# A change to a kernel

A Trainium2 kernel in raw Bass. Each change is traced through the code before it is run; then its result is given, and at the end why.

## The reference

~~~python
import numpy as np
import jax
import jax.numpy as jnp
def _softmax(x, axis=-1):
    return jax.nn.softmax(x, axis=axis)
def _gelu(x):
    return jax.nn.gelu(x, approximate=True)
def _silu(x):
    return jax.nn.silu(x)
def _sigmoid(x):
    return jax.nn.sigmoid(x)
def _layernorm(x, axis=-1, eps=1e-05):
    m = jnp.mean(x, axis=axis, keepdims=True)
    v = jnp.var(x, axis=axis, keepdims=True)
    return (x - m) / jnp.sqrt(v + eps)
def _scatter_add(tgt, idx, src, axis=0):
    return tgt.at[idx].add(src)
def _segment_sum(src, seg, n):
    return jax.ops.segment_sum(src, seg, n)
kernel_name = 'mk_cond_resid_d1_seqx_r8_a8d91d'
def setup_inputs(seed: int=0):
    np.random.seed(seed)
    _w = jnp.asarray
    def _rec_inputs():
        import jax
        import jax.numpy as jnp
        _rk = jax.random.key(seed)
        x = -0.000125 + 0.9999 * jax.random.normal(jax.random.fold_in(_rk, 1), (128, 32, 512), jnp.float32)
        _lenS = 32 - jax.random.randint(jax.random.fold_in(_rk, 7), (128,), 0, max(1, 32 // 4) + 1, jnp.int32)
        _lenS2 = 32 - jax.random.randint(jax.random.fold_in(_rk, 8), (128,), 0, max(1, 32 // 4) + 1, jnp.int32)
        itok_B_3_7 = jax.random.randint(jax.random.fold_in(_rk, 11), (128,), 3, 8, jnp.int32)
        return (x, itok_B_3_7)
    x, itok_B_3_7 = _rec_inputs()
    def _L0_cond_setup():
        import jax, jax.numpy as jnp
        import numpy as np
        MAX_LORAS, OUT, IN = (8, 512, 512)
        B, S = (4, 256)
        key = jax.random.key(seed)
        k1, k2, k3 = jax.random.split(key, 3)
        x = jax.random.normal(k1, (B, S, IN), dtype=jnp.float32)
        weight = jax.random.normal(k2, (MAX_LORAS, OUT, IN), dtype=jnp.float32) * 0.02
        adapter_ids = jax.random.randint(k3, (B,), 0, MAX_LORAS, dtype=jnp.int32)
        return {'x': x, 'weight': weight, 'adapter_ids': adapter_ids}
    _L0_cond_all = _L0_cond_setup()
    _L0_cond_in = {k: v for k, v in _L0_cond_all.items() if k in ('weight',)}
    del _L0_cond_all
    return {'x': x, 'itok_B_3_7': itok_B_3_7, 'L0_cond_weight': _L0_cond_in['weight']}
def reference(x, itok_B_3_7, L0_cond_weight):
    import jax
    import jax.numpy as jnp
    def _L0_cond_ref(x, weight, adapter_ids):
        import jax, jax.numpy as jnp
        import numpy as np
        MAX_LORAS, OUT, IN = (8, 512, 512)
        B, S = (4, 256)
        w = weight[adapter_ids]
        return jnp.einsum('bsi,boi->bso', x, w)
    x = x + _L0_cond_ref(x, L0_cond_weight, itok_B_3_7)
    return x
_drawn_inputs = setup_inputs
def setup_inputs(seed=0):
    import zlib
    import numpy as np
    out = dict(_drawn_inputs(seed))
    spreads = {}
    factors = {}
    for name, (base, spread) in spreads.items():
        noise = np.random.default_rng([zlib.crc32(name.encode()), seed]).standard_normal(out[name].shape)
        drawn = base * np.exp(spread * noise) if base else spread * noise
        out[name] = jnp.asarray(drawn.astype(out[name].dtype))
    for name, factor in factors.items():
        out[name] = (out[name] * factor).astype(out[name].dtype)
    return out
~~~

## The kernel

This version passes the check below. Lines that stand in the diff are not repeated here, as marked.

~~~python
from contextlib import ExitStack
import numpy as np
import concourse.bass as bass
from concourse import mybir
from concourse.alu_op_type import AluOpType as ALU
B, S, D, ADAPTERS = 128, 32, 512, 8
P = 128
# ... lines 8 to 34 stand in the diff
            return ctx.enter_context(nc.sbuf_tensor(name, shape, dt))
        def ps(name, shape, dt):
            return ctx.enter_context(nc.psum_tensor(name, shape, dt))
        def sem(name):
# ... lines 39 to 59 stand in the diff
        ids_i = sb("ids_i", [P, 1], i32)
        is_own = sb("is_own", [P, ADAPTERS], bf16)
        tiles_i = sb("tiles_i", [P, ADAPTERS], i32)
        key = sb("key", [P, ADAPTERS], f32)
        sorted_key = sb("sorted_key", [1, ADAPTERS], i32)
        masked = sb("masked", [P, ADAPTERS], f32)
        own_key = sb("own_key", [P, 1], f32)
        own_rank = sb("own_rank", [P, 1], f32)
# ... lines 68 to 148 stand in the diff
                nc.gpsimd.iota(out_, pattern, base=base, channel_multiplier=per_partition,
                               allow_small_or_imprecise_dtypes=True).then_inc(constants_ready, 1)
            nc.gpsimd.memset(ones[:, :], 1.0).then_inc(constants_ready, 1)
            iota(adapter_no[:, :], [[1, ADAPTERS]], 0, 0)
# ... lines 153 to 246 stand in the diff
            def link(ins):
# ... lines 248 to 269 stand in the diff
            link(nc.vector.tensor_tensor_reduce(out=key[:, :], in0=masked[:, :], in1=tiles_i[:, :], scale=float(SEQS),
                                                scalar=0.0, op0=ALU.mult, op1=ALU.add, accum_out=start_slot[:, 0:1]))
            link(nc.vector.tensor_tensor_reduce(out=key[:, :], in0=earlier_own, in1=is_own[:, :], scale=1.0,
                                                scalar=start_slot[:, 0:1], op0=ALU.mult, op1=ALU.add,
                                                accum_out=slot[:, 0:1]))
# ... lines 275 to 353 stand in the diff
            pe.wait_ge(own_ready, 1)
            nc.tensor.matmul(counts, ones[:, :], is_own[:, :], start=True, stop=True)
# ... lines 356 to 432 stand in the diff
~~~

## The check

Each version is built for the chip and then run in the instruction-level simulator with its race detector on. The run must end, and the outputs must be finite and agree with the reference within bounds. A version can fail by a data race, a semaphore race, a deadlock, NaN or inf, wrong values, a read of memory that it has not written, or a refusal by the build. The simulator fills memory that was never written with NaN and refuses most reads of bytes that still belong to an earlier tile.

## Change 1, to the kernel above

~~~diff
--- before.py
+++ after.py
@@ -8,27 +8,25 @@
 SEQS = P // S
 MIN_TILES = B // SEQS
 MAX_TILES = (B + ADAPTERS * (SEQS - 1)) // SEQS
-UNROLL = 4
-AHEAD = UNROLL
-TABLE = MAX_TILES + AHEAD
+SLOTS = SEQS * MAX_TILES
 CHUNKS = D // P
-Q = 32
-KG = P // Q
-HALVES = 2
-HO = D // HALVES
-QUARTERS = 4
-W_ROUNDS = ADAPTERS - 1
-WARM_UP = 38
-CREDIT = 4
+X_BUFS = 6
+XT_BUFS = 3
+W_BUFS = 3
+OUT_BUFS = 4
+ROUND = MIN_TILES // ADAPTERS
+SP_STORES_FROM = MIN_TILES - ROUND
+FIRST_SLOTS = 4 * SEQS
+WARM_UP = 30
 NO_ROW = B * S
+NO_SEQ = B
 KEY = ADAPTERS
 MAX_KEY = MIN_TILES * KEY + ADAPTERS - 1
-def routed_adapter_kernel(nc, x, ids, weight, out):
+def routed_adapter_kernel(nc, x_t, ids, w_t, out):
     f32, f32r, bf16, i32 = (mybir.dt.float32, mybir.dt.float32r, mybir.dt.bfloat16, mybir.dt.int32)
     COPY = mybir.ActivationFunctionType.Copy
-    x_rows = x.rearrange("b s d -> (b s) d")
+    SP_ENGINE = mybir.EngineType.SP
     out_rows = out.rearrange("b s d -> (b s) d")
-    weight_v = weight.rearrange("a (h m o) (k i) -> a h k o m i", h=HALVES, o=Q, k=KG)
     ctx = ExitStack()
     with ctx:
         def sb(name, shape, dt):
@@ -39,21 +37,20 @@
             return ctx.enter_context(nc.semaphore(name))
         w_hi = sb("w_hi", [P, ADAPTERS, CHUNKS, D], f32r)
         w_lo = sb("w_lo", [P, ADAPTERS, CHUNKS, D], f32r)
-        w_raw = [sb(f"w_raw{h}", [P, HO // Q, P], f32) for h in range(HALVES)]
-        x_tile = [sb(f"x_tile{s}", [P, D], f32) for s in range(UNROLL)]
-        out_tile = [sb(f"out_tile{s}", [P, D], f32) for s in range(UNROLL)]
-        xt_hi = [sb(f"xt_hi{s}", [P, CHUNKS, P], f32r) for s in range(2)]
-        xt_lo = [sb(f"xt_lo{s}", [P, CHUNKS, P], f32r) for s in range(2)]
-        row_of = sb("row_of", [P, TABLE], i32)
-        row_now = [sb(f"row_now{s}", [P, 2], i32) for s in range(UNROLL)]
-        rank_of_tile = sb("rank_of_tile", [1, TABLE], i32)
-        adapter_of_rank = sb("adapter_of_rank", [1, ADAPTERS], i32)
+        w_raw = [sb(f"w_raw{n}", [P, CHUNKS, D], f32) for n in range(W_BUFS)]
+        x_raw = [sb(f"x_raw{n}", [P, SEQS, CHUNKS, S], f32) for n in range(X_BUFS)]
+        xt_hi = [sb(f"xt_hi{n}", [P, CHUNKS, SEQS, S], f32r) for n in range(XT_BUFS)]
+        xt_lo = [sb(f"xt_lo{n}", [P, CHUNKS, SEQS, S], f32r) for n in range(XT_BUFS)]
+        out_tile = [sb(f"out_tile{n}", [P, D], f32) for n in range(OUT_BUFS)]
+        row_of = sb("row_of", [P, MAX_TILES], i32)
+        seq_of = sb("seq_of", [1, SLOTS], i32)
+        rank_of_tile = sb("rank_of_tile", [1, MAX_TILES], i32)
         tile_count = sb("tile_count", [1, 1], i32)
-        identity = sb("identity", [P, P], f32)
+        identity = sb("identity", [P, CHUNKS, P], f32)
         earlier = sb("earlier", [P, P], bf16)
         ones = sb("ones", [P, P], bf16)
         adapter_no = sb("adapter_no", [P, ADAPTERS], f32)
-        slot_no = sb("slot_no", [P, SEQS * TABLE], f32)
+        slot_no = sb("slot_no", [P, SLOTS], f32)
         seq_off = sb("seq_off", [P, P], bf16)
         row_in_seq = sb("row_in_seq", [P, 1], i32)
         row_base = sb("row_base", [P, 1], f32)
@@ -68,81 +65,107 @@
         own_rank_b = sb("own_rank_b", [P, 1], bf16)
         start_slot = sb("start_slot", [P, 1], f32)
         slot = sb("slot", [P, 1], f32)
-        in_slot = sb("in_slot", [P, SEQS * TABLE], bf16)
+        in_slot = sb("in_slot", [P, SLOTS], bf16)
         tiles_f = sb("tiles_f", [1, 1], f32)
         warm = sb("warm", [1, 1], f32)
-        xt_ps = [ps(f"xt_ps{s}", [P, CHUNKS, P], f32) for s in range(2)]
-        w_ps = [ps(f"w_ps{s}", [P, 2, HO], f32) for s in range(2)]
-        out_ps = [ps(f"out_ps{s}", [P, D], f32) for s in range(UNROLL)]
-        w0_ps = [out_ps[0][:, :], out_ps[1][:, :], w_ps[0][:, :, :].rearrange("p c o -> p (c o)"),
-                 w_ps[1][:, :, :].rearrange("p c o -> p (c o)")]
-        route_ps = out_ps[UNROLL - 1]
-        earlier_own = route_ps[:, 0:ADAPTERS]
-        counts = route_ps[:, ADAPTERS:2 * ADAPTERS]
-        seq_of_slot = route_ps[:, 2 * ADAPTERS:2 * ADAPTERS + SEQS * TABLE]
-        rank_sums = out_ps[UNROLL - 2][0:1, 0:TABLE]
+        out_ps = [ps(f"out_ps{n}", [P, D], f32) for n in range(OUT_BUFS)]
+        count_ps = ps("count_ps", [P, 2, ADAPTERS], f32)
+        slot_ps = ps("slot_ps", [P, SLOTS], f32)
+        rank_ps = ps("rank_ps", [1, MAX_TILES], f32)
+        warm_ps = ps("warm_ps", [P, P], f32)
+        counts, earlier_own = count_ps[:, 0, :], count_ps[:, 1, :]
         ids_loaded = sem("ids_loaded")
         constants_ready = sem("constants_ready")
-        buffers_clean = sem("buffers_clean")
+        identity_clean = sem("identity_clean")
         own_ready = sem("own_ready")
         counts_ready = sem("counts_ready")
         ranks_ready = sem("ranks_ready")
         slots_ready = sem("slots_ready")
         slots_summed = sem("slots_summed")
+        seqs_ready = sem("seqs_ready")
         rows_ready = sem("rows_ready")
         tables_ready = sem("tables_ready")
         route_step = sem("route_step")
-        row_copied = sem("row_copied")
-        x_loaded = [sem(f"x_loaded{s}") for s in range(UNROLL)]
-        stored = [sem(f"stored{s}") for s in range(UNROLL)]
-        rank_0_loaded = sem("rank_0_loaded")
-        w_loaded = [sem(f"w_loaded{h}") for h in range(HALVES)]
-        xt_ready = sem("xt_ready")
-        hi_ready = sem("hi_ready")
-        lo_ready = sem("lo_ready")
-        product_ready = sem("product_ready")
-        out_added = sem("out_added")
-        w_turned = sem("w_turned")
+        x_loaded = [sem(f"x_loaded{n}") for n in range(X_BUFS)]
+        w0_loaded = [sem(f"w0_loaded{c}") for c in range(CHUNKS)]
+        w_loaded = [sem(f"w_loaded{n}") for n in range(W_BUFS)]
+        x_hi_ready = sem("x_hi_ready")
+        x_lo_ready = sem("x_lo_ready")
+        w_plus_one = sem("w_plus_one")
         w_hi_ready = sem("w_hi_ready")
         w_lo_ready = sem("w_lo_ready")
-        def done(n):
-            return n + CREDIT
-        def load_rank_0(eng, blocks):
+        product_ready = sem("product_ready")
+        out_copied = sem("out_copied")
+        stored = [sem(f"stored{n}") for n in range(OUT_BUFS)]
+        tail_stored = [sem(f"tail_stored{n}") for n in range(OUT_BUFS)]
+        CONSTANTS = {"ones": 1, "adapter_no": 2, "earlier": 3, "slot_no": 4, "seq_off": 5, "row_in_seq": 6, "identity": 7}
+        def load_rank_0(eng, chunks):
             a = eng.value_load(sorted_key[0:1, 0:1], min_val=0, max_val=MAX_KEY) & (KEY - 1)
-            for n in blocks:
-                eng.dma_start(out_tile[n][:, :], weight[bass.ds(a, 1), n * P:(n + 1) * P, :].rearrange("a o i -> (a o) i")
-                              ).then_inc(rank_0_loaded, 16)
-        CONSTANTS = {"ones": 1, "adapter_no": 2, "earlier": 3, "slot_no": 4, "seq_off": 5, "row_in_seq": 6, "identity": 7}
-        def quarter(w, j, n):
-            u, h = n // 2, n % 2
-            at = w[:, bass.ds(j, 1), 2 * u:2 * u + 2, h * HO:(h + 1) * HO]
-            return at.rearrange("p a c o -> p (a c) o")
+            for c in chunks:
+                eng.dma_start(w_raw[0][:, c, :], w_t[bass.ds(a, 1), :, c, :].rearrange("a p o -> (a p) o")
+                              ).then_inc(w0_loaded[c], 16)
+        def wait_w_loaded(eng, rank, c):
+            if rank == 0:
+                eng.wait_ge(w0_loaded[c], 16)
+            else:
+                loads_into_buffer = rank // W_BUFS + (rank % W_BUFS != 0)
+                eng.wait_ge(w_loaded[rank % W_BUFS], 16 * loads_into_buffer)
+        def weight_steps(t):
+            rank, c = (t - 1) // CHUNKS + 1, (t - 1) % CHUNKS
+            return [(rank, c)] if 1 <= rank < ADAPTERS and t >= 1 else []
+        def conditional(eng, t, tiles):
+            return eng.If(tiles > t)
         block = ctx.enter_context(nc.Block())
         @block.sync
         def _(sp):
             sp.dma_start(ids_i[:, :], ids.rearrange("(b o) -> b o", o=1)).then_inc(ids_loaded, 16)
-            for s in (xt_ready, hi_ready, lo_ready, product_ready, out_added, w_turned, w_hi_ready, w_lo_ready):
-                sp.sem_inc(s, CREDIT)
             sp.wait_ge(ranks_ready, 1)
             load_rank_0(sp, (0, 1))
-            def load_half(h, a, its_key):
-                for k in range(KG):
-                    sp.dma_start(w_raw[h][Q * k:Q * k + Q, :, :],
-                                 weight_v[bass.ds(a, 1), h, k, :, :, :].rearrange("a o m i -> (a o) m i"),
-                                 cond=None if its_key is None else its_key >= KEY).then_inc(w_loaded[h], 16)
-            def adapter(j):
-                return sp.value_load(adapter_of_rank[0:1, bass.ds(j, 1)], min_val=0, max_val=ADAPTERS - 1)
-            sp.wait_ge(ranks_ready, 2)
-            sp.wait_ge(rows_ready, 2)
-            second = adapter(1)
-            for h in range(HALVES):
-                load_half(h, second, None)
-            with sp.Fori(2, ADAPTERS) as j:
-                a = adapter(j)
-                its_key = sp.value_load(sorted_key[0:1, bass.ds(j, 1)], min_val=0, max_val=MAX_KEY)
-                for h in range(HALVES):
-                    sp.wait_ge(w_turned, done(j * QUARTERS - QUARTERS + 3 + h))
-                    load_half(h, a, its_key)
+            def seqs(t):
+                _, values = nc.values_load_multi_w_load_instructions(
+                    seq_of[0:1, SEQS * t:SEQS * t + SEQS], engines=[SP_ENGINE], min_val=0, max_val=NO_SEQ)
+                return values
+            def load_x(t):
+                n = t % X_BUFS
+                if t >= X_BUFS:
+                    sp.wait_ge(x_lo_ready, t - X_BUFS + 1)
+                for m, b in enumerate(seqs(t)):
+                    sp.dma_start(x_raw[n][:, m, :, :], x_t[bass.ds(b, 1), :, :, :].rearrange("b p c r -> (b p) c r")
+                                 ).then_inc(x_loaded[n], 16)
+            def store(t):
+                n = t % OUT_BUFS
+                values = seqs(t)
+                sp.wait_ge(out_copied, t + 1)
+                for m, b in enumerate(values):
+                    sp.dma_start(out[bass.ds(b, 1), :, :].rearrange("b s d -> (b s) d"),
+                                 out_tile[n][S * m:S * m + S, :]).then_inc(tail_stored[n], 16)
+            sp.wait_ge(seqs_ready, 1)
+            for t in range(FIRST_SLOTS // SEQS):
+                load_x(t)
+            sp.wait_ge(seqs_ready, 2)
+            sp.wait_ge(tables_ready, 1)
+            for t in range(FIRST_SLOTS // SEQS, MIN_TILES - X_BUFS):
+                load_x(t)
+            tiles = sp.value_load(tile_count[0:1, 0:1], min_val=MIN_TILES, max_val=MAX_TILES)
+            for t in range(MIN_TILES - X_BUFS, MAX_TILES):
+                if t < MIN_TILES:
+                    load_x(t)
+                if t < MIN_TILES and t >= SP_STORES_FROM:
+                    pass
+            for t in range(SP_STORES_FROM, MAX_TILES):
+                if MIN_TILES <= t + ROUND < MAX_TILES:
+                    with conditional(sp, t + ROUND, tiles):
+                        load_x(t + ROUND)
+                if t < MIN_TILES:
+                    store(t)
+                else:
+                    with conditional(sp, t, tiles):
+                        store(t)
+            for t in range(MIN_TILES - OUT_BUFS, MIN_TILES):
+                sp.wait_ge(tail_stored[t % OUT_BUFS], 16 * SEQS * ((t - SP_STORES_FROM) // OUT_BUFS + 1))
+            for t in range(MIN_TILES, MAX_TILES):
+                with conditional(sp, t, tiles):
+                    sp.wait_ge(tail_stored[t % OUT_BUFS], 16 * SEQS * ((t - SP_STORES_FROM) // OUT_BUFS + 1))
         @block.gpsimd
         def _(pool):
             def iota(out_, pattern, base, per_partition):
@@ -153,94 +176,80 @@
             pool.wait_ge(constants_ready, CONSTANTS["ones"])
             nc.gpsimd.affine_select(out=earlier[:, :], in_=ones[:, :], compare_op=ALU.is_ge, fill=0.0,
                                     base=-1, pattern=[[1, P]], channel_multiplier=-1).then_inc(constants_ready, 1)
-            iota(slot_no[:, :], [[1, SEQS * TABLE]], 0, 0)
+            iota(slot_no[:, :], [[1, SLOTS]], 0, 0)
             iota(seq_off[:, :], [[0, P]], -B, 1)
             nc.gpsimd.iota(row_in_seq[:, :], [[0, 1]], base=0, channel_multiplier=1).then_inc(constants_ready, 1)
-            nc.gpsimd.memset(identity[:, :], 0.0).then_inc(row_copied, 1)
-            pool.wait_ge(row_copied, 1)
-            nc.gpsimd.affine_select(out=identity[:, :], in_=identity[:, :], compare_op=ALU.not_equal, fill=1.0,
-                                    base=0, pattern=[[-1, P]], channel_multiplier=1).then_inc(constants_ready, 1)
-            def gather(s, rows):
+            nc.gpsimd.memset(identity[:, :, :], 0.0).then_inc(identity_clean, 1)
+            pool.wait_ge(identity_clean, 1)
+            nc.gpsimd.affine_select(out=identity[:, :, :], in_=identity[:, :, :], compare_op=ALU.not_equal, fill=1.0,
+                                    base=0, pattern=[[0, CHUNKS], [-1, P]], channel_multiplier=1).then_inc(constants_ready, 1)
+            pool.wait_ge(rows_ready, 1)
+            for t in range(SP_STORES_FROM):
+                n = t % OUT_BUFS
+                pool.wait_ge(out_copied, t + 1)
                 nc.gpsimd.indirect_dma_start(
-                    out=x_tile[s][:, :], out_offset=None, in_=x_rows,
-                    in_offset=bass.IndirectOffsetOnAxis(ap=rows, axis=0),
-                    bounds_check=NO_ROW - 1, oob_is_err=False).then_inc(x_loaded[s], 16)
-            def scatter(s, rows):
-                nc.gpsimd.indirect_dma_start(
-                    out=out_rows, out_offset=bass.IndirectOffsetOnAxis(ap=rows, axis=0),
-                    in_=out_tile[s][:, :], in_offset=None,
-                    bounds_check=NO_ROW - 1, oob_is_err=False).then_inc(stored[s], 16)
-            def take_rows(t, s, round_no):
-                if not (isinstance(round_no, int) and round_no == 0):
-                    pool.wait_ge(stored[s], 16 * round_no)
-                nc.gpsimd.tensor_copy(row_now[s][:, :], row_of[:, bass.ds(t, 2, AHEAD)]).then_inc(row_copied, 1)
-            for s in (2, 3):
-                nc.gpsimd.memset(x_tile[s][:, :], 0.0).then_inc(buffers_clean, 1)
-            pool.wait_ge(rows_ready, 1)
-            pool.wait_ge(buffers_clean, UNROLL)
-            for s in range(UNROLL):
-                gather(s, row_of[:, s:s + 1])
-            pool.wait_ge(rows_ready, 2)
-            take_rows(0, 0, 0)
-            def start_step(t, s, round_no):
-                pool.wait_ge(out_added, done(t + 1))
-                pool.wait_ge(row_copied, t + 2)
-                if not (isinstance(t, int) and t + 1 == MAX_TILES):
-                    take_rows(t + 1, (s + 1) % UNROLL, round_no + (s + 1) // UNROLL)
-            def round_of_steps(r):
-                for s in range(UNROLL):
-                    start_step(r * UNROLL + s, s, r)
-                    gather(s, row_now[s][:, 1:2])
-                    scatter(s, row_now[s][:, 0:1])
-            round_of_steps(0)
-            with pool.Fori(1, W_ROUNDS) as r:
-                round_of_steps(r)
-            tiles = pool.value_load(tile_count[0:1, 0:1], min_val=MIN_TILES, max_val=MAX_TILES)
-            def last_step(t):
-                s = t % UNROLL
-                start_step(t, s, t // UNROLL)
-                if t + AHEAD < MAX_TILES:
-                    with pool.If(tiles > t + AHEAD):
-                        gather(s, row_now[s][:, 1:2])
-                scatter(s, row_now[s][:, 0:1])
-            for t in range(W_ROUNDS * UNROLL, MIN_TILES):
-                last_step(t)
-            for t in range(MIN_TILES, MAX_TILES):
-                with pool.If(tiles > t):
-                    last_step(t)
-            for s in range(UNROLL):
-                pool.wait_ge(stored[s], 16 * ((tiles + (UNROLL - 1 - s)) >> 2))
+                    out=out_rows, out_offset=bass.IndirectOffsetOnAxis(ap=row_of[:, t:t + 1], axis=0),
+                    in_=out_tile[n][:, :], in_offset=None,
+                    bounds_check=NO_ROW - 1, oob_is_err=False).then_inc(stored[n], 16)
+            for n in range(OUT_BUFS):
+                pool.wait_ge(stored[n], 16 * (SP_STORES_FROM // OUT_BUFS))
         @block.scalar
         def _(act):
             act.wait_ge(constants_ready, CONSTANTS["ones"])
             nc.scalar.activation(warm[:, :], ones[0:1, 0:1], COPY)
             act.wait_ge(ranks_ready, 1)
             load_rank_0(act, (2, 3))
-            def split_x(t, s):
-                act.wait_ge(xt_ready, done(t + 1))
-                act.wait_ge(product_ready, done(t - 1))
-                nc.scalar.activation(xt_hi[s % 2][:, :, :], xt_ps[s % 2][:, :, :], COPY).then_inc(hi_ready, 1)
-            def split_weight(j, n):
-                act.wait_ge(w_turned, done(j * QUARTERS + n + 1))
-                nc.scalar.activation(quarter(w_hi, j, n), w_ps[n % 2][:, :, :], COPY).then_inc(w_hi_ready, 1)
-            def split_rank_0(c):
-                act.wait_ge(w_turned, done(c + 1))
-                nc.scalar.activation(w_hi[:, 0, c, :], w0_ps[c], COPY).then_inc(w_hi_ready, 1)
-            split_rank_0(0)
-            split_x(0, 0)
-            split_rank_0(1)
-            split_rank_0(2)
-            split_rank_0(3)
-            with act.Fori(0, W_ROUNDS) as r:
-                for s in range(UNROLL):
-                    split_x(r * UNROLL + s + 1, s + 1)
-                    split_weight(r + 1, s)
-            for t in range(W_ROUNDS * UNROLL + 1, MIN_TILES):
-                split_x(t, t)
+            def load_rank(j):
+                n = j % W_BUFS
+                k = act.value_load(sorted_key[0:1, j:j + 1], min_val=0, max_val=MAX_KEY)
+                if j >= W_BUFS:
+                    act.wait_ge(w_lo_ready, (j - W_BUFS) * CHUNKS + CHUNKS)
+                act.dma_start(w_raw[n][:, :, :], w_t[bass.ds(k & (KEY - 1), 1), :, :, :].rearrange("a p c o -> (a p) c o"),
+                              cond=k >= KEY, max_dma_last_dim=4 * D).then_inc(w_loaded[n], 16)
+            def split_x(t):
+                act.wait_ge(x_loaded[t % X_BUFS], 16 * SEQS * (t // X_BUFS + 1))
+                if t >= XT_BUFS:
+                    act.wait_ge(product_ready, t - XT_BUFS + 1)
+                nc.scalar.activation(xt_hi[t % XT_BUFS][:, :, :, :],
+                                     x_raw[t % X_BUFS][:, :, :, :].rearrange("p m c r -> p c m r"),
+                                     COPY).then_inc(x_hi_ready, 1)
+            def split_weight(j, c):
+                act.wait_ge(w_plus_one, j + CHUNKS if j else c + 1)
+                nc.scalar.activation(w_hi[:, j, c, :], w_raw[j % W_BUFS][:, c, :], COPY).then_inc(w_hi_ready, 1)
+            def copy_out(t):
+                n = t % OUT_BUFS
+                act.wait_ge(product_ready, t + 1)
+                before = t - OUT_BUFS
+                if 0 <= before < SP_STORES_FROM:
+                    act.wait_ge(stored[n], 16 * (before // OUT_BUFS + 1))
+                elif before >= SP_STORES_FROM:
+                    act.wait_ge(tail_stored[n], 16 * SEQS * ((before - SP_STORES_FROM) // OUT_BUFS + 1))
+                nc.scalar.activation(out_tile[n][:, :], out_ps[n][:, :], COPY).then_inc(out_copied, 1)
+            split_weight(0, 0)
+            split_weight(0, 1)
+            split_x(0)
+            split_weight(0, 2)
+            split_weight(0, 3)
+            load_rank(1)
+            split_x(1)
+            load_rank(2)
+            for t in range(MIN_TILES - 2):
+                split_x(t + 2)
+                for j, c in weight_steps(t):
+                    split_weight(j, c)
+                copy_out(t)
+                if t % ROUND == 0 and t // ROUND + 2 < ADAPTERS and t:
+                    load_rank(t // ROUND + 2)
             tiles = act.value_load(tile_count[0:1, 0:1], min_val=MIN_TILES, max_val=MAX_TILES)
-            for t in range(MIN_TILES, MAX_TILES):
-                with act.If(tiles > t):
-                    split_x(t, t)
+            for t in range(MIN_TILES - 2, MAX_TILES):
+                if t + 2 < MAX_TILES:
+                    with conditional(act, t + 2, tiles):
+                        split_x(t + 2)
+                if t < MIN_TILES:
+                    copy_out(t)
+                else:
+                    with conditional(act, t, tiles):
+                        copy_out(t)
         @block.vector
         def _(dve):
             steps = [0]
@@ -248,22 +257,16 @@
                 steps[0] += 1
                 ins.then_inc(route_step, 1)
                 dve.wait_ge(route_step, steps[0])
-            for s in (0, 1):
-                nc.vector.memset(x_tile[s][:, :], 0.0).then_inc(buffers_clean, 1)
-            dve.wait_ge(ids_loaded, 16)
-            dve.wait_ge(constants_ready, CONSTANTS["adapter_no"])
-            nc.vector.tensor_scalar(is_own[:, :], adapter_no[:, :], ids_i[:, 0:1], None, ALU.is_equal).then_inc(own_ready, 1)
             dve.wait_ge(constants_ready, CONSTANTS["row_in_seq"])
             link(nc.vector.tensor_scalar(row_in_seq[:, :], row_in_seq[:, :], S - 1, None, ALU.bitwise_and))
             link(nc.vector.tensor_scalar(row_base[:, :], row_in_seq[:, :], float(NO_ROW), None, ALU.add))
+            dve.wait_ge(ids_loaded, 16)
+            nc.vector.tensor_scalar(is_own[:, :], adapter_no[:, :], ids_i[:, 0:1], None, ALU.is_equal).then_inc(own_ready, 1)
             dve.wait_ge(counts_ready, 1)
             link(nc.vector.tensor_scalar(tiles_i[:, :], counts, 1.0 / SEQS, 0.375, ALU.mult, ALU.add))
             link(nc.vector.scalar_tensor_tensor(out=key[:, :], in0=tiles_i[:, :], scalar=float(KEY),
                                                 in1=adapter_no[:, :], op0=ALU.mult, op1=ALU.add))
             nc.vector.max(sorted_key[0:1, :], key[0:1, :]).then_inc(ranks_ready, 1)
-            dve.wait_ge(ranks_ready, 1)
-            nc.vector.tensor_scalar(adapter_of_rank[0:1, :], sorted_key[0:1, :], KEY - 1, None,
-                                    ALU.bitwise_and).then_inc(ranks_ready, 1)
             link(nc.vector.tensor_tensor_reduce(out=masked[:, :], in0=key[:, :], in1=is_own[:, :], scale=1.0,
                                                 scalar=0.0, op0=ALU.mult, op1=ALU.add, accum_out=own_key[:, 0:1]))
             link(nc.vector.tensor_scalar(masked[:, :], key[:, :], own_key[:, 0:1], None, ALU.is_gt))
@@ -275,79 +278,56 @@
             nc.vector.tensor_scalar(in_slot[:, :], slot_no[:, :], slot[:, 0:1], None, ALU.is_equal).then_inc(slots_ready, 1)
             link(nc.vector.tensor_reduce(out=own_rank[:, :], in_=masked[:, :], axis=mybir.AxisListType.X, op=ALU.add))
             nc.vector.tensor_copy(own_rank_b[:, :], own_rank[:, :]).then_inc(slots_ready, 1)
+            dve.wait_ge(slots_summed, 1)
+            for columns in (slice(0, FIRST_SLOTS), slice(FIRST_SLOTS, SLOTS)):
+                nc.vector.tensor_scalar(seq_of[0:1, columns], slot_ps[0:1, columns], float(NO_SEQ), None,
+                                        ALU.add).then_inc(seqs_ready, 1)
             link(nc.vector.tensor_reduce(out=tiles_f[0:1, :], in_=tiles_i[0:1, :], axis=mybir.AxisListType.X, op=ALU.add))
             nc.vector.tensor_copy(tile_count[0:1, :], tiles_f[0:1, :]).then_inc(tables_ready, 1)
-            dve.wait_ge(slots_summed, 1)
-            by_place = seq_of_slot.rearrange("p (t m) -> p m t", m=SEQS)
-            for columns in (slice(0, AHEAD), slice(AHEAD, TABLE)):
-                for m in range(SEQS):
-                    rows = slice(S * m, S * m + S)
-                    last = nc.vector.tensor_scalar(row_of[rows, columns], by_place[rows, m, columns], float(S),
-                                                   row_base[rows, 0:1], ALU.mult, ALU.add)
-                last.then_inc(rows_ready, 1)
             dve.wait_ge(slots_summed, 2)
-            nc.vector.tensor_copy(rank_of_tile[0:1, :], rank_sums).then_inc(tables_ready, 1)
-            def split_x(t, s):
-                dve.wait_ge(hi_ready, done(t + 1))
-                nc.vector.tensor_tensor(xt_lo[s % 2][:, :, :], xt_ps[s % 2][:, :, :],
-                                        xt_hi[s % 2][:, :, :].bitcast(f32), ALU.subtract).then_inc(lo_ready, 1)
-            def turn_weight(j, n):
-                u, h = n // 2, n % 2
-                dve.wait_ge(w_loaded[h], j * (16 * KG))
-                dve.wait_ge(w_lo_ready, done(j * QUARTERS + n - 1))
-                nc.vector.transpose(
-                    w_ps[n % 2][:, :, :].rearrange("p c (m o) -> p c m o", o=Q),
-                    w_raw[h][:, :, :].rearrange("p m (q c) -> p c m q", c=CHUNKS)[:, 2 * u:2 * u + 2, :, :]
-                ).then_inc(w_turned, 1)
-            def split_weight(j, n):
-                dve.wait_ge(w_hi_ready, done(j * QUARTERS + n + 1))
-                nc.vector.tensor_tensor(quarter(w_lo, j, n), w_ps[n % 2][:, :, :], quarter(w_hi, j, n).bitcast(f32),
+            nc.vector.tensor_copy(rank_of_tile[0:1, :], rank_ps[0:1, :]).then_inc(tables_ready, 1)
+            def add_one(j, chunks):
+                diagonal = w_raw[j % W_BUFS][:, :, :].rearrange("p c (k o) -> p (c k) o", o=P)[
+                    :, chunks.start * (CHUNKS + 1):(chunks.stop - 1) * (CHUNKS + 1) + 1:CHUNKS + 1, :]
+                for c in range(chunks.start, chunks.stop):
+                    wait_w_loaded(dve, j, c)
+                nc.vector.tensor_tensor(diagonal, diagonal, identity[:, chunks, :], ALU.add).then_inc(w_plus_one, 1)
+            def split_weight(j, c):
+                dve.wait_ge(w_hi_ready, j * CHUNKS + c + 1)
+                nc.vector.tensor_tensor(w_lo[:, j, c, :], w_raw[j % W_BUFS][:, c, :], w_hi[:, j, c, :].bitcast(f32),
                                         ALU.subtract).then_inc(w_lo_ready, 1)
-            def add_x(t, s, round_no):
-                dve.wait_ge(product_ready, done(t + 1))
-                if not (isinstance(round_no, int) and round_no == 0):
-                    dve.wait_ge(stored[s], round_no * 16)
-                nc.vector.tensor_tensor(out_tile[s][:, :], out_ps[s][:, :], x_tile[s][:, :],
-                                        ALU.add).then_inc(out_added, 1)
-            def split_rank_0(c):
-                dve.wait_ge(w_hi_ready, done(c + 1))
-                nc.vector.tensor_tensor(w_lo[:, 0, c, :], w0_ps[c], w_hi[:, 0, c, :].bitcast(f32),
-                                        ALU.subtract).then_inc(w_lo_ready, 1)
-            split_rank_0(0)
-            split_x(0, 0)
-            split_rank_0(1)
-            split_rank_0(2)
-            split_rank_0(3)
-            def round_of_steps(r):
-                for s in range(UNROLL):
-                    if isinstance(r, int) and s == 0:
-                        split_x(1, 1)
-                        turn_weight(1, 0)
-                    else:
-                        turn_weight(r + 1, s)
-                        split_x(r * UNROLL + s + 1, s + 1)
-                    if isinstance(r, int) and s == 0:
-                        add_x(0, 0, 0)
-                        split_weight(1, 0)
-                    else:
-                        split_weight(r + 1, s)
-                        add_x(r * UNROLL + s, s, r)
-            round_of_steps(0)
-            with dve.Fori(1, W_ROUNDS) as r:
-                round_of_steps(r)
+            def split_x(t):
+                dve.wait_ge(x_hi_ready, t + 1)
+                nc.vector.tensor_tensor(xt_lo[t % XT_BUFS][:, :, :, :],
+                                        x_raw[t % X_BUFS][:, :, :, :].rearrange("p m c r -> p c m r"),
+                                        xt_hi[t % XT_BUFS][:, :, :, :].bitcast(f32), ALU.subtract).then_inc(x_lo_ready, 1)
+            dve.wait_ge(constants_ready, CONSTANTS["identity"])
+            add_one(0, slice(0, 1))
+            add_one(0, slice(1, 2))
+            split_weight(0, 0)
+            split_x(0)
+            add_one(0, slice(2, 3))
+            split_weight(0, 1)
+            add_one(0, slice(3, 4))
+            split_weight(0, 2)
+            split_weight(0, 3)
+            by_place = slot_ps[:, :].rearrange("p (t m) -> p m t", m=SEQS)
+            for m in range(SEQS):
+                rows = slice(S * m, S * m + S)
+                last = nc.vector.tensor_scalar(row_of[rows, :], by_place[rows, m, :], float(S),
+                                               row_base[rows, 0:1], ALU.mult, ALU.add)
+            last.then_inc(rows_ready, 1)
+            split_x(1)
+            for t in range(MIN_TILES - 2):
+                split_x(t + 2)
+                for j, c in weight_steps(t):
+                    if c == 0:
+                        add_one(j, slice(0, CHUNKS))
+                    split_weight(j, c)
             tiles = dve.value_load(tile_count[0:1, 0:1], min_val=MIN_TILES, max_val=MAX_TILES)
-            def last_step(t):
-                if t + 1 < MIN_TILES:
-                    split_x(t + 1, t + 1)
-                elif t + 1 < MAX_TILES:
-                    with dve.If(tiles > t + 1):
-                        split_x(t + 1, t + 1)
-                add_x(t, t % UNROLL, t // UNROLL)
-            for t in range(W_ROUNDS * UNROLL, MIN_TILES):
-                last_step(t)
             for t in range(MIN_TILES, MAX_TILES):
-                with dve.If(tiles > t):
-                    last_step(t)
+                with conditional(dve, t, tiles):
+                    split_x(t)
         @block.tensor
         def _(pe):
             pe.wait_ge(constants_ready, CONSTANTS["earlier"])
@@ -356,77 +336,50 @@
             nc.tensor.matmul(earlier_own, earlier[:, :], is_own[:, :], start=True, stop=True).then_inc(counts_ready, 1)
             pe.wait_ge(constants_ready, CONSTANTS["seq_off"])
             pe.wait_ge(slots_ready, 1)
-            nc.tensor.matmul(seq_of_slot, seq_off[:, :], in_slot[:, :], start=True, stop=True).then_inc(slots_summed, 1)
+            nc.tensor.matmul(slot_ps[:, :], seq_off[:, :], in_slot[:, :], start=True, stop=True).then_inc(slots_summed, 1)
             pe.wait_ge(slots_ready, 2)
-            nc.tensor.matmul(rank_sums, own_rank_b[:, :], in_slot[:, :].rearrange("b (t m) -> b m t", m=SEQS)[:, 0, :],
+            nc.tensor.matmul(rank_ps[0:1, :], own_rank_b[:, :], in_slot[:, :].rearrange("b (t m) -> b m t", m=SEQS)[:, 0, :],
                              start=True, stop=True).then_inc(slots_summed, 1)
             for _ in range(WARM_UP):
-                nc.tensor.matmul(out_ps[0][:, 0:P], ones[:, :], earlier[:, :], start=True, stop=True)
-            def transpose_x(t, s, round_no):
-                pe.wait_ge(x_loaded[s], round_no * 16 + 16)
-                pe.wait_ge(lo_ready, done(t - 1))
-                rows = x_tile[s][:, :].rearrange("r (j c) -> r c j", c=CHUNKS)
+                nc.tensor.matmul(warm_ps[:, :], ones[:, :], earlier[:, :], start=True, stop=True)
+            def multiply(t, rank):
+                n, k = t % OUT_BUFS, t % XT_BUFS
+                pe.wait_ge(x_lo_ready, t + 1)
+                if t >= OUT_BUFS:
+                    pe.wait_ge(out_copied, t - OUT_BUFS + 1)
+                if t:
+                    pe.wait_ge(w_lo_ready, rank * CHUNKS + CHUNKS)
                 for c in range(CHUNKS):
-                    last = nc.tensor.transpose(xt_ps[s % 2][:, c, :], rows[:, c, :], identity[:, :])
-                last.then_inc(xt_ready, 1)
-            def multiply(t, s, rank):
-                pe.wait_ge(lo_ready, done(t + 1))
-                pe.wait_ge(out_added, done(t - 3))
-                for c in range(CHUNKS):
-                    if isinstance(rank, int):
-                        pe.wait_ge(w_lo_ready, done(c + 1))
-                    elif c % 2 == 0:
-                        pe.wait_ge(w_lo_ready, done(rank * QUARTERS + c + 2))
-                    for n, (left, right) in enumerate(((xt_hi, w_hi), (xt_lo, w_hi), (xt_hi, w_lo))):
-                        last = nc.tensor.matmul(out_ps[s][:, :], left[s % 2][:, c, :],
+                    if t == 0:
+                        pe.wait_ge(w_lo_ready, c + 1)
+                    for i, (left, right) in enumerate(((xt_hi, w_hi), (xt_hi, w_lo), (xt_lo, w_hi))):
+                        last = nc.tensor.matmul(out_ps[n][:, :], left[k][:, c, :, :].rearrange("p m r -> p (m r)"),
                                                 right[:, bass.ds(rank, 1), c, :].rearrange("p a o -> p (a o)"),
-                                                start=(c == 0 and n == 0), stop=(c == CHUNKS - 1 and n == 2))
+                                                start=(c == 0 and i == 0), stop=(c == CHUNKS - 1 and i == 2))
                 last.then_inc(product_ready, 1)
             def rank_of(t):
-                return pe.value_load(rank_of_tile[0:1, bass.ds(t, 1)], min_val=0, max_val=ADAPTERS - 1)
-            pe.wait_ge(constants_ready, CONSTANTS["identity"])
-            pe.wait_ge(rank_0_loaded, 16 * CHUNKS)
-            for c in range(CHUNKS):
-                for n in range(D // P):
-                    rows = out_tile[n][:, :].rearrange("o (j c) -> o c j", c=CHUNKS)
-                    last = nc.tensor.transpose(w0_ps[c][:, n * P:(n + 1) * P], rows[:, c, :], identity[:, :])
-                last.then_inc(w_turned, 1)
-                if c == 0:
-                    transpose_x(0, 0, 0)
+                return pe.value_load(rank_of_tile[0:1, t:t + 1], min_val=0, max_val=ADAPTERS - 1)
+            multiply(0, 0)
             pe.wait_ge(tables_ready, 2)
-            def round_of_steps(r):
-                for s in range(UNROLL):
-                    t = r * UNROLL + s
-                    rank = 0 if isinstance(t, int) and t == 0 else rank_of(t)
-                    transpose_x(t + 1, (s + 1) % UNROLL, r + (s + 1) // UNROLL)
-                    multiply(t, s, rank)
-            round_of_steps(0)
-            with pe.Fori(1, W_ROUNDS) as r:
-                round_of_steps(r)
+            for t in range(1, MIN_TILES):
+                multiply(t, rank_of(t))
             tiles = pe.value_load(tile_count[0:1, 0:1], min_val=MIN_TILES, max_val=MAX_TILES)
-            def last_step(t):
-                rank = rank_of(t)
-                if t + 1 < MIN_TILES:
-                    transpose_x(t + 1, (t + 1) % UNROLL, (t + 1) // UNROLL)
-                elif t + 1 < MAX_TILES:
-                    with pe.If(tiles > t + 1):
-                        transpose_x(t + 1, (t + 1) % UNROLL, (t + 1) // UNROLL)
-                multiply(t, t % UNROLL, rank)
-            for t in range(W_ROUNDS * UNROLL, MIN_TILES):
-                last_step(t)
             for t in range(MIN_TILES, MAX_TILES):
-                with pe.If(tiles > t):
-                    last_step(t)
+                with conditional(pe, t, tiles):
+                    multiply(t, rank_of(t))
 def kernel(**inputs):
     import concourse.bacc as bacc
     from concourse.bass_utils import run_bass_kernel_spmd
+    x = np.asarray(inputs["x"])
+    weight = np.asarray(inputs["L0_cond_weight"])
+    x_t = np.zeros((B + 1, P, CHUNKS, S), x.dtype)
+    x_t[:B] = x.reshape(B, S, CHUNKS, P).transpose(0, 3, 2, 1)
+    w_t = np.ascontiguousarray(weight.reshape(ADAPTERS, D, CHUNKS, P).transpose(0, 3, 2, 1))
+    arrays = {"in_x": x_t, "in_ids": np.ascontiguousarray(inputs["itok_B_3_7"]), "in_weight": w_t}
     nc = bacc.Bacc("TRN2", target_bir_lowering=False, num_devices=1)
-    arrays, args = {}, []
-    for name in ("x", "itok_B_3_7", "L0_cond_weight"):
-        a = np.ascontiguousarray(inputs[name])
-        arrays[f"in_{name}"] = a
-        args.append(nc.dram_tensor(f"in_{name}", a.shape, mybir.dt.from_np(a.dtype), kind="ExternalInput").ap())
-    out = nc.dram_tensor("out", (B, S, D), mybir.dt.float32, kind="ExternalOutput").ap()
+    args = [nc.dram_tensor(name, a.shape, mybir.dt.from_np(a.dtype), kind="ExternalInput").ap()
+            for name, a in arrays.items()]
+    out = nc.dram_tensor("out", (B + 1, S, D), mybir.dt.float32, kind="ExternalOutput").ap()
     routed_adapter_kernel(nc, *args, out)
     result = run_bass_kernel_spmd(nc, [arrays], core_ids=[0])
-    return result.results[0]["out"]
+    return np.asarray(result.results[0]["out"])[:B]
~~~

### Trace

1. Hunks in order.
- Constants: SEQS=4, MIN_TILES=32, MAX_TILES=(128+24)//4=38, SLOTS=152, ROUND=4, SP_STORES_FROM=28, FIRST_SLOTS=16, NO_SEQ=128. CREDIT is removed.
- Signature: host-transposed `x_t`, `w_t`.
- SBUF: `w_raw`×3, `x_raw`×6, `xt_hi/lo`×3, `out_tile`×4, `seq_of`, a 3-D `identity`.
- PSUM: `out_ps`×4, `count_ps`, `slot_ps`, `rank_ps`, `warm_ps`. New semaphores. SP loads x per sequence and stores tiles 28 onward.
- Pool: keeps the constants and scatters tiles 0..27. ACT: weight loads, hi splits, `copy_out`.
- DVE head: reordered; the wait `ranks_ready, 1` and `adapter_of_rank` are removed.
- DVE tail: `seq_of`, `add_one`, lo splits, `row_of` moved later.
- PE: no transposes, unrolled `multiply`. Host: x and out get a 129th row.

2. Space. Per partition: `w_hi`+`w_lo` 2×64 KiB=128, `w_raw` 24, `x_raw` 12, `xt` 12, `out_tile` 8, `identity` 2. That is 186 KiB plus about 2.5 KiB of tables, against about 208 usable. PSUM holds eight tensors, each within 2 KiB, so at most eight banks. Both fit.

3. The two matmuls into `count_ps`. Each has start and stop, and nothing accumulates, so the second start clears bits, not data. DVE reads only after `counts_ready`, which sits on the second matmul. The removed memsets guarded out-of-bounds gathers; an empty slot now sums to 0, `seq_of`=128, and loads the zero row of `x_t`. No unwritten x remains.

4. The removed wait after `max`. `max` reads `key[0:1]`. Its neighbour reads `key` and writes `masked`, with no conflict. The later `tensor_tensor_reduce(out=key...)` overwrites `key` two links on. Each link waits on a later DVE instruction than `max`, and the Trainium skill, page "PSUM — Partial Sum Buffer", gives the VectorE queue as strict FIFO. Whether the detector accepts that as ordering this write after the read, the Trainium skill does not say. A possible race at most.

5. Weight counts. `w_plus_one` gets 4 increments for rank 0, then one per rank: rank j gives 4+j, matching `j + CHUNKS if j else c + 1`. `weight_steps(t)` gives rank 1 at t=1..4 and rank 7 at t=25..28, inside `range(30)`. Loads into buffers: rank 1→16 on `w_loaded[1]`, rank 2→16 on [2], rank 3: 3//3+0=1→16 on [0], correct because rank 0 uses `w0_loaded`. Rank 4: 2→32, rank 6: 2→32, rank 7: 3→48. All match. `load_rank(j)` waits `w_lo_ready >= (j-3)*4+4`, the last reader of that buffer. ACT issues ranks 3..7 at t=4,8,12,16,20.

6. Skipped loads. Ids lie in 3..7, so ranks 5..7 have zero tiles and `cond=k >= KEY` is false. The buffers then hold ranks 2, 3 and 4, all written and finite. `add_one` changes them after their `w_lo` on DVE, and no tile uses those ranks. The passing code also waited on semaphores of conditional DMAs, past loads of ranks 5..7 whose `cond` was false, and it passed.

7. Can PE wait on a rank that ACT splits too late? `multiply(t)` waits `w_lo_ready >= 4*rank+4`. Keys sort by descending tile count. Rank r's last chunk is split in ACT iteration 4r, before `copy_out(4r)`, after `copy_out(4r-1)` and `split_x(4r+2)`, which needs product 4r. So tiles below 4r must not belong to rank r. With five adapters sharing at least 32 tiles, rank 0 has at least 7; with about 26 sequences each, rank r starts near 7r. No cycle.

8. The x ring on SP. `load_x(t)` for t≥6 waits `x_lo_ready >= t-5`, after both readers of the buffer. ACT waits `64*(t//6+1)`, and only four DMAs are in flight per semaphore, so the count is exact. Loads 0..31 are unconditional. In the tail loop t=28 loads tile 32 (needs `x_lo` 27), then stores 28. At t=29 it loads 33, and so on up to t=33 loading 37.

9. Tail cycle? ACT at t=30 runs `split_x(32)` (load 32, product 30), then `copy_out(30)`. At t=31 it runs `split_x(33)`; load 33 comes after `store(28)`, which needs `out_copied >= 29`, already given at t=28. At t=32, `split_x(34)` needs load 34, after `store(29)`. `copy_out(32)` waits `tail_stored[0] >= 64`, from `store(28)`. At t=35, load 37 follows `store(32)`. Everything resolves. `copy_out(28..31)` wait `stored[n] >= 112`; Pool issues 7 scatters per buffer, giving 112.

10. PSUM and `xt` reuse. `multiply` waits `out_copied >= t-3` before overwriting `out_ps[n]`. `xt_hi[k]` is rewritten after `product_ready >= t-2`. `xt_lo[k]` follows `x_hi_ready >= t+1`, which carries that order. PE's reads of `xt_hi` and `w_hi` are covered through the lo semaphores.

11. Tables. SP reads `seq_of` after `seqs_ready` 1 and 2, and `tile_count` after `tables_ready` 1. PE reads both tables after `tables_ready` 2. ACT has no direct wait before reading `tile_count`, but it has waited on `w_plus_one`, incremented by later DVE instructions. DVE reads its own `tile_count` after many waits. Pool waits `rows_ready` 1, which sits on the last of four `row_of` writes.

12. DRAM writes to `out`. Every real sequence occupies one slot, so its rows are written once. Empty slots now point at sequence 128. For Pool, the row is `0*32 + 4096 + r`, above `bounds_check=4095`, so it is dropped. For SP, `store(t)` issues four plain DMAs to `out[bass.ds(b, 1)]` with no condition and no wait between them. With b=128 for an empty slot, each writes `out[128]`.

13. Do two such writes occur? Padding fills the end of each adapter's last tile. Five counts sum to 128, so total padding is 4·tiles−128, a multiple of 4. Unless it is zero, tiles≥33. Tiles 28 to tiles−1 hold the last tile of rank 4. Rank 3's last tile falls there only if rank 4 has few tiles; with about 5–6 tiles, rank 4 starts near 27–29, so sometimes. The smallest count n4 leaves 0, 1, 2 or 3 empty slots. Two or three empty slots give two DMAs in one `store` writing the same 64 KiB of DRAM. They share `tail_stored[n]`, and nothing orders them. The Trainium skill, page "DMA: Bandwidth & Descriptors", states that DMAs on one queue are not ordered and that only the completion semaphore orders them. This is a write-write race whenever two empty slots fall in tiles 28 onward, roughly half of inputs. The row is discarded on the host, so values stay right.

14. Arithmetic. `w_t[a,p,c,o]=W[a,o,128c+p]`. The diagonal slice picks blocks index 5c of `(c k)`, that is k=c, columns 128c..128c+127, where `identity` has 1 at o=p. This adds I, the residual. The three products hi·hi, hi·lo, lo·hi are kept. Output partitions (m r) match `S*m` in the stores. `add_one` takes f32 operands with strided dims and start partition 0, which is legal.

15. Weighing. No deadlock, space fault or wrong value follows from the printed lines. The unordered stores to `out[128]` are a real race, dependent on the drawn ids, and are met late in the run. The `key` overwrite of step 4 is a weaker candidate of the same kind. Register use by many unrolled value loads is a build risk the lines do not settle. Together the race candidates slightly outweigh a pass, so a data race is forecast.

Verdict before the run: it fails with a data race (chance of passing: 40 in 100).

### Result

The version failed with a data race.

~~~text
RaceCondition: Single-core race (core 0)
WRITE(out) without proper synchronization with prior op WRITE(out) that updates tail_stored1 to 96, but this WRITE only waited on tail_stored1 >= 64. Both are SDMA packets (numbered per (queue, engine) ring, over the whole run, in the order their producers registered them): prior is packets on HWDGE queue of SP (qSPDynamicHW) engines 0,1,2,3,4,5,6,7,8,9,10,11,12,13,14,15 (#160 on engine 0); current is packets on HWDGE queue of SP (qSPDynamicHW) engines 0,1,2,3,4,5,6,7,8,9,10,11,12,13,14,15 (#161 on engine 0): same ring (engine 0), but no packet from #160 up to (not including) #161 carries DMB  [cut]
Prior Instruction I-2652 :  SP DMACopy out=[dt.float32@out_set:R[SP_tmp_2650][[512, 32], [1, 512]], R64[SP_bcreg1_lo:SP_bcreg1_hi]] in=[dt.float32@out_tile1_set+16384:[[512, 32], [1, 512]], R64[SP_bcreg1_lo:SP_bcreg1_hi]] queue=qSPDynamicHW mode=Copy oob_is_err=True cce_op=AluOpType.bypass single_packet=False ant_dge_precooked=True  update:S[tail_stored1]+=16
Current Instruction I-2657 :  SP DMACopy out=[dt.float32@out_set:R[SP_tmp_2655][[512, 32], [1, 512]], R64[SP_bcreg1_lo:SP_bcreg1_hi]] in=[dt.float32@out_tile1_set+32768:[[512, 32], [1, 512]], R64[SP_bcreg1_lo:SP_bcreg1_hi]] queue=qSPDynamicHW mode=Copy oob_is_err=True cce_op=AluOpType.bypass single_packet=False ant_dge_precooked=True  update:S[tail_stored1]+=16
~~~

## Trying a fix

Step 13 found it. The message's two DMAs, `out_tile1_set+16384` and `+32768`, are `m` = 1 and 2 of `store(33)`, raising `tail_stored1` to 96 and 112, both aimed at `out[128]`. Empty slots must not write; `cond` also covers empties of different tiles.

~~~diff
--- before.py
+++ after.py
@@ -139,5 +139,5 @@
                 for m, b in enumerate(values):
                     sp.dma_start(out[bass.ds(b, 1), :, :].rearrange("b s d -> (b s) d"),
-                                 out_tile[n][S * m:S * m + S, :]).then_inc(tail_stored[n], 16)
+                                 out_tile[n][S * m:S * m + S, :], cond=b < NO_SEQ).then_inc(tail_stored[n], 16)
             sp.wait_ge(seqs_ready, 1)
             for t in range(FIRST_SLOTS // SEQS):
~~~

Only real sequences then write, each to its own block of `out`, so no two writes meet. The waits still expect 64 per tile; the passing version waited on `w_loaded` past false `cond` loads, which shows that a skipped DMA still increments. Left are register use by the added comparisons, whether the detector drops a skipped write, and a fault in the last conditional tiles that this one hid. These weigh less than the closed race. Chance of passing: 77 in 100.

The patched version passed the check.

The run confirms that no unordered writes to `out` remain and that skipped stores still bring `tail_stored` to its counts; the build took the comparisons. It covers one draw of ids, and the patched version was not run on a chip. The patch cures the fault: an empty slot writes nothing, and no wait is added. It gives up only the dummy writes. The loads of row 128 of `x_t` only read it, so they need no mending.

## Why change 1 failed

The rule is in the message and in the Trainium skill, page "DMA: Bandwidth & Descriptors": one queue does not order two DMAs' writes; the wait on a completion semaphore does. Before the change, Pool scattered all tiles with `bounds_check=NO_ROW - 1`, which dropped the rows of empty slots, so no two writes met.

On a chip (not run) the writes would be unordered but harmless: the host drops that row with `[:B]`.

The trace in hindsight. Steps 12 and 13 decided it, by the real cause. One claim in step 13 is too wide: "whenever two empty slots fall in tiles 28 onward". Stores four or more tiles apart are ordered, since `store(t+4)` waits on `out_copied`, and `copy_out(t+4)` waited on `tail_stored[n]`; only stores at most three tiles apart can race. "Roughly half of inputs" was a guess. Step 13 also calls rank 4's count the smallest; the key orders by tile count and then by adapter number, so rank 4 has the fewest tiles of the five used adapters, not always the fewest sequences.

The failing run reported no race on the `key` overwrite of step 4, and the patched version passed with those lines unchanged. The same pass confirms this for step 6: in the simulator the waits of ranks 5 to 7 are met although their loads are skipped. The register risk of step 15 fell away, since both versions built and ran.

To carry over. When a bounds-checked scatter is replaced by plain DMAs with a table-given destination, work out where padding entries point. If several share one dummy row, check that a completion wait separates those writes, that each has its own row, or that the padding writes are skipped.
